# A change to a kernel

A Trainium2 kernel in Tile for eight cores. Each change is traced through the code before it is run; then its result is given, and at the end why.

## The inputs

From the reference program:

~~~python
kernel_name = 'mk_adaln_d1_jaxref_r8_5e3a0b'
~~~

The reference program's inputs, by name, type and shape, before any split over the cores:

~~~text
L0_attn_x: bfloat16 [4, 1024, 128]
L0_attn_W_q: bfloat16 [128, 128]
L0_attn_W_k: bfloat16 [128, 128]
L0_attn_W_v: bfloat16 [128, 128]
L0_attn_W_o: bfloat16 [128, 128]
L0_ffn_sg: bfloat16 [352, 128]
L0_ffn_su: bfloat16 [352, 128]
L0_ffn_sd: bfloat16 [128, 352]
L0_ffn_rg: bfloat16 [7, 352, 128]
L0_ffn_ru: bfloat16 [7, 352, 128]
L0_ffn_rd: bfloat16 [7, 128, 352]
L0_ffn_wr: bfloat16 [7, 128]
L0_ffn_rb: bfloat16 [7]
L0_c: bfloat16 [4, 128]
L0_wmod: bfloat16 [128, 768]
~~~

## The kernel

This version passes the check below.

~~~python
import numpy as np
import ml_dtypes
import concourse.bass as bass
import concourse.tile as tile
from concourse import mybir
BF = mybir.dt.bfloat16
F32 = mybir.dt.float32
I32 = mybir.dt.int32
U32 = mybir.dt.uint32
ALU = mybir.AluOpType
ACT = mybir.ActivationFunctionType
AX = mybir.AxisListType
NT = 22
I_DIM = 352
EPS = 1e-5
def input_shard_spec():
    return {
        "L0_attn_x": (("core_a", "core_b"), None, None),
        "L0_c": (("core_a", "core_b"), None),
    }
def _tables():
    bf = ml_dtypes.bfloat16
    d = 8
    inv = 10000.0 ** (-2.0 * np.arange(4, dtype=np.float64) / d)
    pos = np.arange(1024, dtype=np.float64)
    ang = pos[None, :] * inv[:, None]
    cos = np.cos(ang)
    sin = np.sin(ang)
    ck = np.zeros((128, 1024))
    sk = np.zeros((128, 1024))
    for p in range(128):
        i = (p % 8) // 2
        ck[p] = cos[i]
        sk[p] = -sin[i] if p % 2 == 0 else sin[i]
    tok = np.arange(1792)
    tok = tok // 128 * 128 + tok % 64 * 2 + tok % 128 // 64
    cp_, sp_ = ck[:, tok[:1024]], sk[:, tok[:1024]]
    ktab = np.concatenate([cp_[:, :512], sp_[:, :512], cp_[:, 512:], sp_[:, 512:]], axis=1).astype(bf)
    sc = 1.0 / np.sqrt(8.0)
    qtab = np.zeros((2, 128, 128 + 512 * 2))
    k = np.arange(128)[:, None]
    i = np.arange(64)[None, :]
    j = tok[None, :]
    kk = tok[:128, None]
    mrow = np.zeros((2, 128, 1792))
    for par in range(2):
        mrow[par] = np.where(j <= 2 * k + par + 768, 0.0, -1e30)
        qtab[par, :, 0:64] = np.where(kk <= 2 * i + par, 0.0, -30000.0)
        qtab[par, :, 64:128] = np.where(kk <= 2 * i + par, 1.0, 0.0)
        for g in range(2):
            sl = slice(512 * g + par, 512 * g + 512, 2)
            qtab[par, :, 128 + 512 * g : 384 + 512 * g] = ck[:, sl] * sc
            qtab[par, :, 384 + 512 * g : 640 + 512 * g] = sk[:, sl] * sc
    qtab = qtab.astype(bf)
    cst = np.zeros((128, 128 + 128 + 16 + 8))
    cst[:, 0:128] = np.eye(128)
    for p in range(128):
        cst[p ^ 1, 128 + p] = 1.0
        cst[p, 256 + p // 8] = 1.0
    cst[:, 272:280] = np.arange(8)[None, :]
    return ktab, qtab, cst.astype(bf), mrow.astype(bf)
def kernel(tc, ins, outs):
    nc = tc.nc
    out = outs[0]
    V, S, G, T = nc.vector, nc.scalar, nc.gpsimd, nc.tensor
    ktab_np, qtab_np, cst_np, mrow_np = _tables()
    mrow_d = nc.inline_tensor(mrow_np, name="mrow")
    ktab_d = nc.inline_tensor(ktab_np, name="ktab")
    qtab_d = nc.inline_tensor(qtab_np, name="qtab")
    cst_d = nc.inline_tensor(cst_np, name="cst")
    x_in = ins["L0_attn_x"]
    with (
        tc.sbuf_pool(name="const", bufs=1) as cp,
        tc.sbuf_pool(name="work", bufs=2) as wp,
        tc.sbuf_pool(name="pp", bufs=8) as pp,
        tc.psum_pool(name="acc", bufs=1) as ap,
        tc.psum_pool(name="aux", bufs=1) as xp,
        tc.tile_pool(name="dram", bufs=2, space=bass.MemoryType.DRAM) as dp,
    ):
        NOSYNC = mybir.DependencyInfo(mybir.DependencyClass.NoSync, mybir.DependencyReason.DATA)
        def after(a, b):
            tc.add_manual_dep(a.ins, b.ins.name, NOSYNC, reason="order")
        def aux(shape, dt=F32, name="aux"):
            return xp.tile(shape, dt, tag="aux", name=name)
        zz = cp.tile([128, 288], BF, name="zz")
        V.memset(zz[:], 0.0)
        hp_cm = tc.psum_pool(name="hp", bufs=6)
        hp = hp_cm.__enter__()
        def head(shape, dt=F32, name="head"):
            return hp.tile(shape, dt, tag="hp", name=name)
        wmt = head([128, 512], name="warm")
        def warm(n):
            for _ in range(n):
                T.matmul(wmt[:, 0:256], zz[:, 0:128], zz[:, 0:256], start=True, stop=True)
        with tc.manual_schedule(engines={mybir.EngineType.PE}):
            parp = T.snap(T.partition_id() % 2)
            warm(11)
        xt = cp.tile([128, 2, 2, 2, 128], BF, name="xt")
        xv = x_in[0, :, :].rearrange("(f k p j) d -> f k p j d", f=2, k=2, j=2)
        cst = cp.tile([128, 280], BF, name="cst")
        cT = cp.tile([128, 1], BF, name="cT")
        wmod = cp.tile([128, 768], BF, name="wmod")
        wnat = cp.tile([128, 4, 128], BF, name="wnat")
        ktab = cp.tile([128, 2, 2, 512], BF, name="ktab")
        qtab = cp.tile([128, 1152], BF, name="qtab")
        xq = cp.tile([128, 4, 128], BF, name="xq")
        gT = cp.tile([128, 1, NT * 128], BF, name="gT")
        uT = cp.tile([128, 1, NT * 128], BF, name="uT")
        dnat = cp.tile([128, NT * 128], BF, name="dnat")
        dsc = cp.tile([128, NT * 128], BF, name="dsc")
        dT = cp.tile([128, NT, 128], BF, name="dT")
        usp = cp.tile([128, 12, 128], BF, name="usp")
        wr = cp.tile([16, 128], BF, name="wr")
        rb = cp.tile([128, 8], BF, name="rb")
        epst = cp.tile([128, 1], F32, name="epst")
        V.memset(epst[:], EPS)
        V.memset(wr[:], 0.0)
        V.memset(rb[:], -1e30)
        sp = nc.sync
        S.preload_act_table_set("natural_log_exp_and_others")
        wn = ["L0_attn_W_q", "L0_attn_W_k", "L0_attn_W_v", "L0_attn_W_o"]
        ktv = ktab_d[:, :].rearrange("p (f c t) -> p f c t", f=2, c=2)
        sp.dma_start(out=xt[:, 0], in_=xv[0].rearrange("k p j d -> p k j d"))
        sp.dma_start(out=cT[:], in_=ins["L0_c"][:, :].rearrange("o d -> d o"))
        sp.dma_start(out=cst[:], in_=cst_d[:, :])
        sp.dma_start(out=wnat[:, 1, :], in_=ins[wn[1]][:, :])
        sp.dma_start(out=wmod[:, 0:256], in_=ins["L0_wmod"][:, 0:256])
        sp.dma_start(out=wnat[:, 0, :], in_=ins[wn[0]][:, :])
        sp.dma_start(out=ktab[:, 0, :, :], in_=ktv[:, 0, :, :])
        sp.dma_start(out=wnat[:, 2, :], in_=ins[wn[2]][:, :])
        apar = S.snap(S.partition_id() % 2)
        S.dma_start(out=qtab[:, 0:640], in_=qtab_d[bass.ds(apar, 1), :, 0:640].squeeze(0))
        pid = sp.partition_id()
        par = sp.snap(pid % 2)
        sp.dma_start(out=wmod[:, 256:768], in_=ins["L0_wmod"][:, 256:768])
        sp.dma_start(out=xt[:, 1], in_=xv[1].rearrange("k p j d -> p k j d"))
        sp.dma_start(out=ktab[:, 1, :, :], in_=ktv[:, 1, :, :])
        sp.dma_start(out=qtab[:, 640:1152], in_=qtab_d[bass.ds(par, 1), :, 640:1152].squeeze(0))
        sp.dma_start(out=wnat[:, 3, :], in_=ins[wn[3]][:, :])
        xqv = x_in[0, :, :].rearrange("(b p two) d -> two p b d", two=2, p=128)
        sp.dma_start(out=xq[:], in_=xqv[bass.ds(par, 1), :, :, :].squeeze(0))
        sp.dma_start(out=wr[0:7, :], in_=ins["L0_ffn_wr"][:, :])
        sp.dma_start(out=rb[:, 0:7], in_=ins["L0_ffn_rb"][:].unsqueeze(0).to_broadcast([128, 7]))
        sp.dma_start(out=dnat[:, 0:352], in_=ins["L0_ffn_sd"][:, :])
        sp.dma_start(
            out=dnat[:, 352:2816].rearrange("h (e i) -> h e i", e=7),
            in_=ins["L0_ffn_rd"][:, :, :].rearrange("e h i -> h e i"),
        )
        for t, s_, r_ in ((gT, "L0_ffn_sg", "L0_ffn_rg"), (uT, "L0_ffn_su", "L0_ffn_ru")):
            sp.dma_start_transpose(out=t[:, :, 0:352], in_=ins[s_][:, :])
            sp.dma_start_transpose(out=t[:, :, 352:2816], in_=ins[r_][:, :, :].rearrange("e i h -> (e i) h"))
        ident = cst[:, 0:128]
        perm = cst[:, 128:256]
        hmask = cst[:, 256:272]
        iota8 = cst[:, 272:280]
        mhalf = cp.tile([128, 4], F32, name="mhalf")
        G.memset(mhalf[:], -0.5)
        einv = cp.tile([128, 2], F32, name="einv")
        G.memset(einv[:], float(np.exp(-1.0)))
        hmf = cp.tile([128, 16], F32, name="hmf")
        G.tensor_copy(hmf[:], hmask)
        hmx = cp.tile([128, 16, 256], BF, name="hmx")
        G.tensor_copy(hmx[:], hmask.unsqueeze(2).to_broadcast([128, 16, 256]))
        maskd = qtab[:, 0:64]
        keep = qtab[:, 64:128]
        sg = cp.tile([128, 3], F32, name="sg")
        sc = cp.tile([128, 2], BF, name="sc")
        mod = cp.tile([128, 6], F32, name="mod")
        modc = cp.tile([128, 4], F32, name="modc")
        def mod_part(i0, i1):
            pm = aux([128, 512], name="pm")
            for i in range(i0, i1):
                T.matmul(pm[:, 2 * i : 2 * i + 2], wmod[:, i * 128 : i * 128 + 128], sc[:], start=True, stop=True)
            return pm
        def mod_sum(pm, i0, i1):
            V.tensor_reduce(mod[:, i0:i1], pm[:, 2 * i0 : 2 * i1].rearrange("p (i t) -> p i t", t=2), AX.X, ALU.add)
        pws = [ap.tile([128, 2, 128], BF, tag="acc", name="pw")] + [head([128, 2, 128], BF, name="pw") for _ in range(2)]
        wT = cp.tile([128, 5, 128], BF, name="wT")
        def wtrans(j):
            for i in range(1 if j == 2 else 2):
                T.transpose(pws[j][:, i, :], wnat[:, (1, 0, 2)[j], :], perm if i else ident)
        def wcopy(j):
            n = 1 if j == 2 else 2
            S.activation(wT[:, 2 * j : 2 * j + n, :], pws[j][:, 0:n, :], ACT.Copy)
        hT = cp.tile([128, 1024], BF, name="hT")
        kT = cp.tile([128, 1024], BF, name="kT")
        vau = cp.tile([128, 8, 16, 9], BF, name="vau")
        qm = cp.tile([128, 16, 2, 256], BF, name="qm")
        pz4 = [cp.tile([128, 4, 256], BF, name=f"pz4_{i}") for i in range(3)]
        pz16 = [cp.tile([128, 16, 128], BF, name=f"pz16_{i}") for i in range(2)]
        G.memset(vau[:], 1.0)
        for t in pz4 + pz16:
            G.memset(t[:, :, 0:64], 0.0)
        q3 = [cp.tile([128, 256], BF, name=f"q3_{hf}") for hf in range(2)]
        xh = [cp.tile([128, 4, 128], BF, name=f"xh_{hf}") for hf in range(2)]
        xf = [xt[:, hf].rearrange("p k j d -> p (k j) d") for hf in range(2)]
        mvs = [cp.tile([128, 4, 2], F32, name=f"mv_{hf}") for hf in range(2)]
        rss = [cp.tile([128, 4], F32, name=f"rs_{hf}") for hf in range(2)]
        def stats(hf):
            st = wp.tile([128, 4, 6], F32, name="st")
            for k in range(4):
                V.bn_stats(st[:, k, :], xf[hf][:, k, :])
            for k in range(4):
                V.bn_aggr(mvs[hf][:, k, :], st[:, k, :])
        def xhat(hf, k):
            V.tensor_scalar(xh[hf][:, k, :], xf[hf][:, k, :], mvs[hf][:, k, 0:1], rss[hf][:, k : k + 1], ALU.subtract, ALU.mult)
        def hT_out(hf, k):
            return hT[:, hf * 512 + k * 256 : hf * 512 + k * 256 + 256].rearrange("p (h j t) -> p j h t", h=2, j=2)
        def ptv(a):
            return a.rearrange("p j (h t) -> p j h t", h=2)
        def two(wi, rhs, pa_, pb_):
            T.matmul(pa_, wT[:, wi, :], rhs, start=True, stop=True)
            T.matmul(pb_, wT[:, wi + 1, :], rhs, start=True, stop=True)
        def rope(pa_, pb_, tc_, ts_, dst):
            t1 = wp.tile([128, 256], BF, name="t1")
            t2 = wp.tile([128, 256], BF, name="t2")
            V.tensor_tensor(t1[:], pa_, tc_, ALU.mult)
            V.tensor_tensor(t2[:], pb_, ts_, ALU.mult)
            return V.tensor_tensor(dst, t1[:], t2[:], ALU.add)
        def krhs(hf, k):
            c = hf * 512 + k * 256
            tb = ktab[:, hf, :, k * 256 : k * 256 + 256]
            return hT[:, c : c + 256], tb[:, 0, :], tb[:, 1, :], kT[:, c : c + 256]
        def qrhs(hf):
            o = 128 + 512 * hf
            return hT[:, hf * 512 : hf * 512 + 512].rearrange("p (k j t) -> p k j t", k=4, j=2)[:, :, bass.ds(parp, 1), :].squeeze(2), qtab[:, o : o + 256], qtab[:, o + 256 : o + 512], q3[hf][:]
        def kpart(hf, k):
            pb = aux([128, 2, 256], name="pk")
            r, tc_, ts_, dst = krhs(hf, k)
            two(0, r, pb[:, 0, :], pb[:, 1, :])
            rope(pb[:, 0, :], pb[:, 1, :], tc_, ts_, dst)
        def mask(hf, h, n=1, c=0, w=256):
            if n == 1:
                return V.tensor_scalar(qm[:, h, hf, :], q3[hf][:], hmask[:, h : h + 1], None, ALU.mult)
            return V.tensor_tensor(
                qm[:, h : h + n, hf, c : c + w],
                q3[hf][:, c : c + w].unsqueeze(1).to_broadcast([128, n, w]),
                hmx[:, h : h + n, 0:w],
                ALU.mult,
            )
        def vmm(hf):
            pv = aux([128, 4, 128], name="pv")
            for k in range(4):
                T.matmul(pv[:, k, :], hT[:, hf * 512 + k * 128 : hf * 512 + k * 128 + 128], wT[:, 4, :], start=True, stop=True)
            return vau[:, hf * 4 : hf * 4 + 4, :, 0:8], pv[:].rearrange("p k (h d) -> p k h d", d=8)
        def front0():
            stats(0)
            S.activation(sg[:, 0:1], cT[:], ACT.Exp, scale=-1.0)
            S.activation(sg[:, 1:2], sg[:, 0:1], ACT.Ln, bias=1.0)
            S.activation(sg[:, 2:3], sg[:, 1:2], ACT.Exp, scale=-1.0)
            V.tensor_tensor(sg[:, 0:1], sg[:, 2:3], cT[:], ALU.mult)
            V.tensor_copy(sc[:, 0:1], sg[:, 0:1])
            V.tensor_tensor(sc[:, 1:2], sg[:, 0:1], sc[:, 0:1], ALU.subtract)
            rr = wp.tile([128, 4], F32, name="rr")
            S.activation(rr[:], mvs[0][:, :, 1], ACT.Ln, bias=epst[:, 0:1])
            S.activation(rss[0][:], rr[:], ACT.Exp, scale=-0.5)
            wtrans(0)
            pm = mod_part(0, 2)
            mr = wp.tile([128, 1], F32, name="mr")
            V.scalar_tensor_tensor(mr[:], mvs[0][:, 3, 0:1], -1.0, rss[0][:, 3:4], ALU.mult, ALU.mult)
            S.activation(xh[0][:, 3, :], xf[0][:, 3, :], ACT.Identity, scale=rss[0][:, 3:4], bias=mr[:])
            wcopy(0)
            pts = [head([128, 2, 128], BF, name="pt")[:] for _ in range(2)]
            xhat(0, 0)
            mod_sum(pm, 0, 2)
            xhat(0, 1)
            V.tensor_scalar(modc[:, 0:1], mod[:, 1:2], 1.0, None, ALU.add)
            xhat(0, 2)
            for k in range(4):
                T.transpose(pts[k // 2][:, k % 2, :], xh[0][:, k, :], ident)
                if k == 1:
                    wtrans(1)
                    wcopy(1)
            V.tensor_scalar(hT_out(0, 0), ptv(pts[0]), modc[:, 0:1], mod[:, 0:1], ALU.mult, ALU.add)
            S.activation(hT_out(0, 1), ptv(pts[1]), ACT.Identity, scale=modc[:, 0:1], bias=mod[:, 0:1])
            warm(3)
            pk = [head([128, 256], name="pk")[:] for _ in range(4)]
            kr, kc, ks, kd = krhs(0, 0)
            two(0, kr, pk[0], pk[1])
            warm(1)
            qr, qc, qs, qd = qrhs(0)
            two(2, qr, pk[2], pk[3])
            t = [wp.tile([128, 256], BF, name=f"hr{i}", bufs=1) for i in range(4)]
            V.tensor_tensor(t[0][:], pk[0], kc, ALU.mult)
            wtrans(2)
            S.activation(t[1][:], pk[1], ACT.Copy)
            S.activation(t[3][:], pk[3], ACT.Copy)
            wcopy(2)
            dst, src = vmm(0)
            V.tensor_tensor(t[2][:], pk[2], qc, ALU.mult)
            V.tensor_tensor(t[1][:], t[1][:], ks, ALU.mult)
            V.tensor_tensor(t[3][:], t[3][:], qs, ALU.mult)
            V.tensor_tensor(kd, t[0][:], t[1][:], ALU.add)
            V.tensor_tensor(qd, t[2][:], t[3][:], ALU.add)
            S.activation(qm[:, 3, 0, :], q3[0][:], ACT.Copy, scale=hmf[:, 3:4])
            S.activation(dst, src, ACT.Copy)
            warm(4)
            for h in range(3):
                mask(0, h)
            for h in (4, 8, 12):
                mask(0, h, 4)
        def front1():
            stats(1)
            rr = wp.tile([128, 4], F32, name="rr")
            V.tensor_scalar_add(rr[:], mvs[1][:, :, 1], EPS)
            G.tensor_tensor(rss[1][:], rr[:], mhalf[:], ALU.pow)
            yield
            for k in range(4):
                xhat(1, k)
            yield
            ptb = aux([128, 4, 128], BF, name="pt")
            for k in range(4):
                T.transpose(ptb[:, k, :], xh[1][:, k, :], ident)
            for k in range(2):
                V.tensor_scalar(hT_out(1, k), ptv(ptb[:, 2 * k : 2 * k + 2, :]), modc[:, 0:1], mod[:, 0:1], ALU.mult, ALU.add)
            yield
            pb = aux([128, 2, 256], name="pk")
            r, tc_, ts_, dst = qrhs(1)
            two(2, r, pb[:, 0, :], pb[:, 1, :])
            rope(pb[:, 0, :], pb[:, 1, :], tc_, ts_, dst)
            yield
            for h in (0, 8):
                mask(1, h, 8, 0, 128)
            yield
            kpart(1, 0)
            yield
            dst, src = vmm(1)
            V.tensor_copy(dst, src)
            yield
            for h in (0, 8):
                mask(1, h, 8, 128, 128)
                yield
        cnt = {"z4": 0, "z16": 0}
        last_exp = [None]
        jobs = []
        for seg, (Q0, W, kts) in enumerate(((0, 256, (0, 1, 3, 2)), (256, 128, (0, 1, 2, 4, 5, 3)), (384, 128, (0, 1, 2, 3, 6, 7, 4, 5)))):
            for kt in kts:
                w = W - max(0, 64 * kt - Q0)
                nh = 2 * (512 // w)
                for h0 in range(0, 16, nh):
                    jobs.append((seg, Q0, W, kt, h0, nh, w))
        first = {seg: min(i for i, j in enumerate(jobs) if j[0] == seg) for seg in range(3)}
        accs = {}
        def post(ji):
            seg, Q0, W, kt, h0, nh, w = jobs[ji]
            return 64 * kt >= Q0 and (seg > 0 or w == 64)
        def score(ji):
            seg, Q0, W, kt, h0, nh, w = jobs[ji]
            nb = nh // 2
            g, qo = Q0 // 256, Q0 % 256
            scp = big([128, 2, 512], name="scp")
            diag = 64 * kt >= Q0 and not post(ji)
            bias = []
            for a in range(2 if diag else 0):
                bias.append(T.matmul(
                    scp[:, a, 0 : nb * w].rearrange("p (b c) -> p b c", b=nb)[:, :, 0:64],
                    ident,
                    maskd.unsqueeze(1).to_broadcast([128, nb, 64]),
                    start=True, stop=False, skip_group_check=True,
                ))
            for i in range(nh):
                mm = T.matmul(
                    scp[:, i // nb, (i % nb) * w : (i % nb) * w + w],
                    kT[:, kt * 128 : kt * 128 + 128],
                    qm[:, h0 + i, g, qo + W - w : qo + W],
                    start=not diag, stop=True, skip_group_check=diag,
                )
                if diag:
                    after(mm, bias[i // nb])
            return scp
        def expo(ji, scp):
            seg, Q0, W, kt, h0, nh, w = jobs[ji]
            nb = nh // 2
            odd = (W - w) % 128 == 64
            pad = 64 if odd else 0
            if odd:
                if nh == 4:
                    P = pz4[cnt["z4"] % 3]
                    cnt["z4"] += 1
                else:
                    P = pz16[cnt["z16"] % 2]
                    cnt["z16"] += 1
            else:
                P = pp.tile([128, nh, w], BF, tag="P", name="P")
            last_exp[0] = S.activation(
                P[:, :, pad : pad + w].rearrange("p (a b) c -> p a b c", a=2),
                scp[:, :, 0 : nb * w].rearrange("p a (b c) -> p a b c", b=nb),
                ACT.Exp,
            )
            return P
        def mask_post(ji, P):
            if post(ji):
                seg, Q0, W, kt, h0, nh, w = jobs[ji]
                pad = 64 if (W - w) % 128 == 64 else 0
                pd = P[:, :, pad : pad + 64]
                V.tensor_tensor(pd, pd, keep.unsqueeze(1).to_broadcast([128, nh, 64]), ALU.mult)
        def pv(ji, P):
            seg, Q0, W, kt, h0, nh, w = jobs[ji]
            nblk = W // 128
            if ji == first[seg]:
                accs[seg] = [ap.tile([128, 512], F32, tag="acc", name="acc"), None]
            acc, z0 = accs[seg]
            cb = (W - w) // 128 * 128
            for i in range(nh):
                for b in range(cb // 128, nblk):
                    a0 = b * 144 + (h0 + i) * 9
                    mm = T.matmul(
                        acc[:, a0 : a0 + 9],
                        P[:, i, 128 * b - cb : 128 * b - cb + 128],
                        vau[:, kt, h0 + i, :],
                        start=z0 is None, stop=False, skip_group_check=True,
                    )
                    if z0 is None:
                        accs[seg][1] = z0 = mm
                    else:
                        after(mm, z0)
        def attention(hooks):
            N = len(jobs)
            sc = {0: score(0), 1: score(1)}
            Ps = {}
            for ji in range(N + 1):
                if ji < N:
                    Ps[ji] = expo(ji, sc.pop(ji))
                    if ji + 2 < N:
                        sc[ji + 2] = score(ji + 2)
                for jo in sorted(Ps):
                    if jo <= ji - 1 - (2 * post(jo) or jo == first[jobs[jo][0]]) or (jo < ji and ji == N) or (jo < ji and jobs[ji][0] != jobs[jo][0]):
                        pv(jo, Ps.pop(jo))
                for h in hooks.get(ji, ()):
                    h()
                if ji < N:
                    mask_post(ji, Ps[ji])
        wrT = cp.tile([128, 8], F32, name="wrT")
        woT = cp.tile([128, 1, 128], BF, name="woT")
        identf = cp.tile([128, 128], F32, name="identf")
        wrbs = []
        def late_mod():
            mod_sum(mod_part(2, 6), 2, 6)
            G.tensor_scalar(modc[:, 1:2], mod[:, 4:5], 1.0, None, ALU.add)
            gs = cp.tile([128, 2], F32, name="gs")
            gg = cp.tile([128, 2], F32, name="gg")
            gv = mod[:].rearrange("p (a b) -> p a b", b=3)[:, :, 2]
            G.tensor_scalar(gs[:], gv, 0.0, 2.0, ALU.is_ge, ALU.mult)
            G.tensor_scalar(gs[:], gs[:], -1.0, None, ALU.add)
            G.tensor_tensor(gg[:], gs[:], gv, ALU.mult)
            G.tensor_scalar(gg[:], gg[:], 0.25, None, ALU.max)
            G.tensor_tensor(modc[:, 2:4], gg[:], gs[:], ALU.mult)
            wos = cp.tile([128, 128], BF, name="wos")
            G.tensor_scalar(wos[:], wnat[:, 3, :], modc[:, 2:3], None, ALU.mult)
            sp.dma_start_transpose(out=woT[:], in_=wos[:])
            G.tensor_copy(identf[:], ident)
            wrb = cp.tile([128, 1, 16], BF, name="wrb")
            sp.dma_start_transpose(out=wrb[:], in_=wr[:])
            wrbs.append(wrb)
        def late_u():
            G.memset(usp[:], 0.0)
            for i, (t, o) in enumerate(((2, 96), (5, 64), (8, 32), (13, 96), (16, 64), (19, 32))):
                G.tensor_copy(usp[:, 2 * i, 0:o], uT[:, 0, t * 128 : t * 128 + o])
                G.tensor_copy(usp[:, 2 * i + 1, o:128], uT[:, 0, t * 128 + o : t * 128 + 128])
        def late_d():
            V.tensor_copy(wrT[:], wrbs[0][:, 0, 0:8])
            V.tensor_scalar(dsc[:], dnat[:], modc[:, 3:4], None, ALU.mult)
            sp.dma_start_transpose(out=dT[:], in_=dsc[:])
        res = {}
        x1a = cp.tile([128, 4, 128], F32, name="x1a")
        h2a = cp.tile([128, 4, 128], BF, name="h2a")
        h2wa = cp.tile([128, 7, 4, 128], BF, name="h2wa")
        oa = cp.tile([128, 4, 16, 8], BF, name="oa")
        wall = cp.tile([128, 7, 384], BF, name="wall")
        wstr = cp.tile([128, 6, 512], BF, name="wstr")
        def norm(acc, u0, nb):
            av = acc[:, 0 : nb * 144].rearrange("p (b h e) -> p b h e", b=nb, e=9)
            rec = wp.tile([128, nb, 16], F32, name="rec")
            V.reciprocal(rec[:], av[:, :, :, 8])
            V.tensor_tensor(oa[:, u0 : u0 + nb], av[:, :, :, 0:8], rec[:].unsqueeze(3).to_broadcast([128, nb, 16, 8]), ALU.mult)
        def chain(u0, nb, late=False, dyn=False):
            bs = range(nb)
            us = bass.ds(u0, 1) if dyn else slice(u0, u0 + nb)
            o, x1, h2, h2w, xq_ = oa[:, us], x1a[:, us], h2a[:, us], h2wa[:, :, us], xq[:, us]
            po = aux([128, nb, 128], BF, name="po")
            for b in bs:
                T.transpose(po[:, b, :], o[:, b, :, :].rearrange("p h d -> p (h d)"), ident)
            oT = wp.tile([128, nb, 128], BF, name="oT")
            V.tensor_copy(oT[:], po[:])
            yield
            pa = aux([128, nb, 128], name="pa")
            for b in bs:
                T.matmul(pa[:, b, :], oT[:, b, :], woT[:, 0, :], start=True, stop=True)
            V.tensor_tensor(x1, pa[:], xq_, ALU.add)
            st = wp.tile([128, nb, 6], F32, name="st2")
            mv = wp.tile([128, nb, 2], F32, name="mv2")
            ve = wp.tile([128, nb], F32, name="ve2")
            for b in bs:
                V.bn_stats(st[:, b, :], x1[:, b, :])
            for b in bs:
                V.bn_aggr(mv[:, b, :], st[:, b, :])
            V.tensor_scalar_add(ve[:], mv[:, :, 1], EPS)
            y = wp.tile([128, nb], F32, name="y2")
            G.tensor_tensor(y[:], ve[:], mhalf[:, 0:nb], ALU.pow)
            yield
            xh = wp.tile([128, nb, 128], F32, name="xh2")
            for b in bs:
                V.tensor_scalar(xh[:, b, :], x1[:, b, :], mv[:, b, 0:1], y[:, b : b + 1], ALU.subtract, ALU.mult)
            yield
            p2 = aux([128, nb, 128], F32, name="p2")
            for b in bs:
                T.transpose(p2[:, b, :], xh[:, b, :], identf[:])
            h2f = wp.tile([128, nb, 128], F32, name="h2f")
            V.tensor_scalar(h2f[:], p2[:], modc[:, 1:2], mod[:, 3:4], ALU.mult, ALU.add)
            V.tensor_scalar(h2, p2[:], modc[:, 1:2], mod[:, 3:4], ALU.mult, ALU.add)
            yield
            pl = aux([128, nb, 8], name="pl")
            for b in bs:
                T.matmul(pl[:, b, :], h2f[:, b, :], wrT[:], start=True, stop=True)
            lg = wp.tile([128, nb, 8], F32, name="lg")
            V.tensor_tensor(lg[:], pl[:], rb[:].unsqueeze(1).to_broadcast([128, nb, 8]), ALU.add)
            m8 = wp.tile([128, nb, 8], F32, name="m8")
            i8 = wp.tile([128, nb, 8], U32, name="i8")
            for b in bs:
                V.max(m8[:, b, :], lg[:, b, :])
            dl = wp.tile([128, nb], F32, name="dl")
            V.tensor_tensor(dl[:], m8[:, :, 0], m8[:, :, 1], ALU.subtract)
            th = wp.tile([128, nb], F32, name="th")
            if not late:
                G.tensor_tensor(th[:], einv[:, 0:nb], dl[:], ALU.pow)
            for b in bs:
                V.max_index(i8[:, b, :], m8[:, b, :], lg[:, b, :])
            idf = wp.tile([128, nb, 2], F32, name="idf")
            V.tensor_copy(idf[:], i8[:, :, 0:2])
            yield
            ws = wp.tile([128, nb, 2], F32, name="ws")
            if not late:
                V.tensor_scalar_add(dl[:], th[:], 1.0)
                V.reciprocal(ws[:, :, 0], dl[:])
                V.tensor_tensor(ws[:, :, 1], ws[:, :, 0], th[:], ALU.mult)
            else:
                S.activation(th[:], dl[:], ACT.Tanh, scale=0.5)
                G.tensor_scalar(ws[:, :, 0], th[:], 0.5, 0.5, ALU.mult, ALU.add)
                G.tensor_scalar(ws[:, :, 1], th[:], -0.5, 0.5, ALU.mult, ALU.add)
            wa = wp.tile([128, nb, 8], F32, name="wa")
            wb = wp.tile([128, nb, 8], F32, name="wb")
            wt = wp.tile([128, nb, 8], BF, name="wt")
            E = G if late else V
            for b in bs:
                E.tensor_scalar(wa[:, b, :], iota8, idf[:, b, 0:1], ws[:, b, 0:1], ALU.is_equal, ALU.mult)
                E.tensor_scalar(wb[:, b, :], iota8, idf[:, b, 1:2], ws[:, b, 1:2], ALU.is_equal, ALU.mult)
            E.tensor_tensor(wt[:, :, 1:8], wa[:, :, 0:7], wb[:, :, 0:7], ALU.add)
            if not late:
                E.memset(wt[:, :, 0:1], 1.0)
                yield
                pw = aux([8, nb, 128], BF, name="pwt")
                for b in bs:
                    T.transpose(pw[:, b, :], wt[:, b, :], ident)
                wtT = wp.tile([8, nb * 128], BF, name="wtT")
                V.tensor_copy(wtT[:], pw[:].rearrange("e b t -> e (b t)"))
                dw = dp.tile([8, nb * 128], BF, name="dw")
                sp.dma_start(out=dw[:], in_=wtT[:])
                c0, n = (0, 128) if dyn else (u0 * 128, nb * 128)
                dst = wp.tile([128, 6, 128], BF, name="wtmp", bufs=1) if dyn else wstr
                if not dyn:
                    sp.dma_start(out=wall[:, :, c0 : c0 + n], in_=dw[1:8, :].unsqueeze(0).to_broadcast([128, 7, n]))
                for k, o_ in enumerate((96, 64, 32)):
                    for p0, p1, e in ((0, o_, k), (o_, 128, k + 1)):
                        sp.dma_start(
                            out=dst[p0:p1, k : k + 4 : 3, c0 : c0 + n],
                            in_=dw[e : e + 5 : 4, :].unsqueeze(0).to_broadcast([p1 - p0, 2, n]),
                        )
                if dyn:
                    V.tensor_copy(wstr[:].rearrange("p s (u t) -> p u s t", t=128)[:, us].squeeze(1), dst[:])
                else:
                    yield
                    for e0, e1 in ((0, 1), (1, 3), (3, 5), (5, 7)):
                        if e0 == 3:
                            yield
                        G.tensor_tensor(h2w[:, e0:e1], wall[:, e0:e1, c0 : c0 + n].rearrange("p e (b t) -> p e b t", b=nb), h2.unsqueeze(1).to_broadcast([128, e1 - e0, nb, 128]), ALU.mult)
            for e0 in range(0, 7 if late or dyn else 0, 8 // nb):
                yield
                ne = min(8 // nb, 7 - e0)
                pb = aux([128, 8 // nb, nb, 128], BF, name="pb")
                for e in range(ne):
                    for b in bs:
                        T.transpose(pb[:, e, b, :], wt[:, b, e0 + e + 1 : e0 + e + 2].to_broadcast([128, 128]), ident)
                V.tensor_tensor(
                    h2w[:, e0 : e0 + ne],
                    pb[:, 0:ne],
                    h2.unsqueeze(1).to_broadcast([128, ne, nb, 128]),
                    ALU.mult,
                )
            yield
        straddle = {t: i for i, t in enumerate((2, 5, 8, 13, 16, 19))}
        def up(dst, t, u0, n):
            nb = n // 128
            h2 = h2a[:, u0 : u0 + nb].rearrange("p b t -> p (b t)")
            h2w = h2wa[:, :, u0 : u0 + nb].rearrange("p e b t -> p e (b t)")
            e = t * 128 // I_DIM
            ps = [(e, uT[:, 0, t * 128 : t * 128 + 128])]
            if t in straddle and u0 < 3:
                ps = [(0, ps[0][1])]
            elif t in straddle:
                i = straddle[t]
                ps = [(e, usp[:, 2 * i, :]), (e + 1, usp[:, 2 * i + 1, :])]
            p = None
            for k, (e, w_) in enumerate(ps):
                r = h2 if e == 0 else h2w[:, e - 1, :]
                mm = T.matmul(dst, w_, r, start=(k == 0), stop=(k == len(ps) - 1))
                if p is not None:
                    after(mm, p)
                p = mm
        def gu(ts, u0, cols, ns):
            n = len(ts)
            ps = big([128, 2, n, cols], name="gu")
            h2 = h2a[:, u0 : u0 + cols // 128].rearrange("p b t -> p (b t)")
            for i, t in enumerate(ts):
                T.matmul(ps[:, 0, i, :], gT[:, 0, t * 128 : t * 128 + 128], h2, start=True, stop=True)
            for i, t in enumerate(ts):
                up(ps[:, 1, i, :], t, u0, cols)
            return ps
        def glu(ps, ts, u0, cols, ns, copy):
            n = len(ts)
            sl = wp.tile([128, n, cols], BF, tag="sl", name="sl", bufs=4)
            S.activation(sl[:], ps[:, 0], ACT.Silu)
            if ns:
                s0 = straddle[ts[0]]
                V.tensor_tensor(sl[:, 0:ns], sl[:, 0:ns], wstr[:, s0 : s0 + ns, u0 * 128 : u0 * 128 + cols], ALU.mult)
            hm = wp.tile([128, n, cols], BF, tag="hm", name="hm", bufs=5)
            src = ps[:, 1]
            if copy:
                ub = wp.tile([128, n, cols], BF, tag="ub", name="ub", bufs=3)
                S.activation(ub[:], src, ACT.Copy)
                src = ub[:]
            V.tensor_tensor(hm[:], src, sl[:], ALU.mult)
            return hm
        chunks = [(ts, 0, 256, 2 * (ts[0] in (2, 8, 16))) for ts in ((0,), (1, 3), (2, 5), (4, 6), (7, 9), (8, 13), (10, 11), (12, 14), (16, 19), (15, 17), (18, 20), (21,))]
        chunks += [(ts, 2, 128, ns) for ts, ns in (((0, 1, 3, 4), 0), ((2, 5, 8, 13), 4), ((6, 7, 9, 10), 0), ((16, 19, 11, 12), 2), ((14, 15, 17, 18), 0), ((20, 21), 0))]
        chunks += [(tuple(range(t, min(t + 4, NT))), 3, 128, 0) for t in range(0, NT, 4)]
        copies = {i for i, c in enumerate(chunks) if c[3]} | {4, 7, 10, 14, 17, 19}
        pre = []
        def ffn(hooks):
            acc = ap.tile([128, 512], F32, tag="acc", name="dn")
            z = [None]
            hms = {}
            def down(i):
                ts, u, cols, ns = chunks[i]
                hm = hms.pop(i)
                for k, t in enumerate(ts):
                    for b in range(cols // 128):
                        a0 = (u + b) * 128
                        mm = T.matmul(acc[:, a0 : a0 + 128], hm[:, k, b * 128 : b * 128 + 128], dT[:, t, :], start=z[0] is None, stop=False, skip_group_check=True)
                        if z[0] is None:
                            z[0] = mm
                        else:
                            after(mm, z[0])
                if ts[-1] == NT - 1:
                    w = cols // 128
                    y = wp.tile([128, cols], BF, name=f"y{u}")
                    V.tensor_tensor(y[:], acc[:, u * 128 : u * 128 + cols], x1a[:, u : u + w].rearrange("p b d -> p (b d)"), ALU.add)
                    for b in range(w):
                        send(u + b, y[:, b * 128 : b * 128 + 128])
            for i, (ts, u, cols, ns) in enumerate(chunks):
                hms[i] = glu(pre[i], ts, u, cols, ns, i in copies)
                for h in hooks.get(i, ()):
                    h()
                if len(pre) < len(chunks):
                    pre.append(gu(*chunks[len(pre)]))
                for j in sorted(hms):
                    if j < i or (u < 3 and not ns):
                        down(j)
            down(len(chunks) - 1)
        ov = out[:, :, :].rearrange("b (q p two) d -> q p b two d", q=4, p=128, two=2)
        def send(q, y):
            ev = cp.tile([128, 8, 128], BF, name=f"every{q}")
            with tc.collective(replica_groups=[list(range(8))], shared_outs=[ev[:]], sems=1) as cc:
                (recv,) = cc.sems
                cc.remote_dma_broadcast_einops(ev[:], y, remote_sem=recv, repeat="R p d -> S p R d")
                cc.wait_inc(recv, 16, acquire=[ev[:]])
            nc.sync.dma_start(out=ov[q], in_=ev[:].rearrange("p (b two) d -> p b two d", two=2))
        ENG = {mybir.EngineType.PE, mybir.EngineType.Activation}
        ENG = ENG | {mybir.EngineType.DVE}
        DV = {mybir.EngineType.DVE, mybir.EngineType.Pool}
        m1 = tc.manual_schedule(engines=(ENG - DV) | {mybir.EngineType.Pool})
        m1.__enter__()
        m2 = tc.manual_schedule(engines=ENG | DV)
        m2.__enter__()
        front0()
        f1 = front1()
        def step():
            next(f1, None)
        hp_cm.__exit__(None, None, None)
        sc_pool_cm = tc.psum_pool(name="scp", bufs=3, reuse_waits="tile")
        bp = sc_pool_cm.__enter__()
        def big(shape, dt=F32, name="big"):
            return bp.tile(shape, dt, tag="big", name=name)
        def drain(gen):
            for _ in gen or ():
                pass
        flag = cp.tile([1, 1], I32, name="flag")
        onesf = cp.tile([16, 1], F32, name="onesf")
        G.memset(onesf[:], 1.0)
        sq = cp.tile([128, 1536], BF, name="sq")
        def squares():
            V.tensor_tensor(sq[:, 0:256], q3[0][:], q3[0][:], ALU.mult)
            V.tensor_tensor(sq[:, 256:512], q3[1][:], q3[1][:], ALU.mult)
            V.tensor_tensor(sq[:, 512:1024], kT[:, 0:512], kT[:, 0:512], ALU.mult)
        def squares2():
            V.tensor_tensor(sq[:, 1024:1536], kT[:, 512:1024], kT[:, 512:1024], ALU.mult)
        def guard():
            ps = aux([128, 12, 16], name="ps")
            for i in range(12):
                T.matmul(ps[:, i, :], sq[:, i * 128 : i * 128 + 128], hmask, start=True, stop=True)
            nm = cp.tile([128, 2, 16], F32, name="nmx")
            pv = ps[:].rearrange("p t h -> p h t")
            V.tensor_reduce(nm[:, 0, :], pv[:, :, 0:4], AX.X, ALU.max)
            V.tensor_reduce(nm[:, 1, :], pv[:, :, 4:12], AX.X, ALU.max)
            yield
            pt = aux([16, 2, 128], name="pnt")
            for i in range(2):
                T.transpose(pt[:, i, :], nm[:, i, :], identf[:])
            mq = cp.tile([16, 4], F32, name="mq")
            V.tensor_reduce(mq[:, 0:2], pt[:], AX.X, ALU.max)
            V.tensor_tensor(mq[:, 2:3], mq[:, 0:1], mq[:, 1:2], ALU.mult)
            V.tensor_scalar(mq[:, 3:4], mq[:, 2:3], 75.0 * 75.0, None, ALU.is_le)
            yield
            pc = aux([1, 1], name="pc")
            T.matmul(pc[:], mq[:, 3:4], onesf[:], start=True, stop=True)
            V.tensor_copy(flag[:], pc[:])
        gd = guard()
        def slow():
            bm = wp.tile([128, 1792], BF, name="bm", bufs=1)
            sp.dma_start(out=bm[:], in_=mrow_d[bass.ds(par, 1)].squeeze(0))
            qf = qm[:].rearrange("p h g c -> p (h g c)")
            with tc.For_i(0, 4) as u:
                with tc.For_i(0, 16) as h:
                    off = h * 512 + u * 128
                    ss = wp.tile([128, 1024], F32, name="ss", bufs=1)
                    for c in (0, 512):
                        sc_ = aux([128, 512], name="ssc")
                        T.matmul(sc_[:], qf[:, bass.ds(off, 128)], kT[:, c : c + 512], start=True, stop=True)
                        V.tensor_tensor(ss[:, c : c + 512], sc_[:], bm[:, bass.ds(768 + c - u * 256, 512)], ALU.add)
                    nm = wp.tile([128, 2], F32, name="nm", bufs=1)
                    V.tensor_reduce(nm[:, 0:1], ss[:], AX.X, ALU.max)
                    V.tensor_scalar(nm[:, 1:2], nm[:, 0:1], -1.0, None, ALU.mult)
                    pr = wp.tile([128, 1024], BF, name="pr", bufs=1)
                    S.activation(pr[:], ss[:], ACT.Exp, bias=nm[:, 1:2])
                    pt = aux([128, 1024], BF, name="spt")
                    for c in range(0, 1024, 128):
                        T.transpose(pt[:, c : c + 128], pr[:, c : c + 128], ident)
                    pts = wp.tile([128, 1024], BF, name="pts", bufs=1)
                    V.tensor_copy(pts[:], pt[:])
                    so = aux([128, 9], name="so")
                    for kt in range(8):
                        T.matmul(so[:], pts[:, kt * 128 : kt * 128 + 128], vau[:, kt, bass.ds(h, 1), :].squeeze(1), start=(kt == 0), stop=(kt == 7))
                    V.reciprocal(nm[:, 0:1], so[:, 8:9])
                    V.tensor_scalar(oa[:, bass.ds(u, 1), bass.ds(h, 1), :].rearrange("p a b d -> p (a b d)"), so[:, 0:8], nm[:, 0:1], None, ALU.mult)
                drain(chain(u, 1, dyn=True))
        ch = {}
        def start(seg, u0, nb):
            norm(accs[seg][0], u0, nb)
            if seg < 2:
                ch[seg] = chain(u0, nb)
        def c0():
            next(ch[0], None)
        def c1():
            next(ch[1], None)
        def gs():
            next(gd, None)
        okv = []
        def fpre():
            pre.append(gu(*chunks[len(pre)]))
        def c2():
            next(ch[2], None)
        def load():
            okv.append(nc.values_load(flag[0:1, 0:1]))
        b1, b2, N = first[1], first[2], len(jobs)
        hooks = {
            0: [step],
            1: [lambda: kpart(0, 1)],
            2: [late_mod],
            3: [step],
            4: [step],
            5: [step],
            6: [step],
            7: [step, late_u],
            8: [squares],
            9: [step],
            b1: [lambda: start(0, 0, 2)],
            b1 + 1: [late_d],
            b1 + 2: [c0],
            b1 + 3: [c0, step],
            b1 + 4: [lambda: kpart(1, 1)],
            b1 + 6: [c0, step],
            b1 + 8: [c0],
            b1 + 10: [c0, squares2],
            b2: [lambda: start(1, 2, 1)],
            b2 + 1: [c0],
            b2 + 2: [c1],
            b2 + 3: [c0],
            b2 + 4: [c1],
            b2 + 5: [gs],
            b2 + 6: [c0, c1],
            b2 + 7: [gs],
            b2 + 8: [c1],
            b2 + 10: [gs],
            b2 + 11: [c1],
            b2 + 13: [c1, load, c0, fpre],
            N: [lambda: start(2, 3, 1), c1, fpre, fpre],
        }
        attention(hooks)
        drain(ch[0])
        drain(f1)
        drain(gd)
        m2.__exit__(None, None, None)
        with tc.If(okv[0] < 16):
            slow()
        ch[2] = chain(3, 1, late=True)
        ffn({1: [c2], 3: [c2], 5: [c1, c1], 6: [c2], 7: [c2], 9: [c2], 11: [c2], 13: [c2]})
        drain(ch[1])
        drain(ch[2])
        m1.__exit__(None, None, None)
        sc_pool_cm.__exit__(None, None, None)
~~~

## The check

Each version is built for the chip and then run in the instruction-level simulator with its race detector on. The run must end, and the outputs must be finite and agree with the reference within bounds. A version can fail by a data race, a semaphore race, a deadlock, NaN or inf, wrong values, a read of memory that it has not written, or a refusal by the build. The simulator fills memory that was never written with NaN and refuses most reads of bytes that still belong to an earlier tile. Tile gives a tile its slot at its first write; tiles of one tag take their slots in the order in which the code first writes them, while other ready work may be reordered; a deadlock over slots is found when the kernel is built.

## Change 1, to the kernel above

~~~diff
--- before.py
+++ after.py
@@ -608,7 +608,10 @@
                 p = mm
         def gu(ts, u0, cols, ns):
             n = len(ts)
-            ps = big([128, 2, n, cols], name="gu")
+            if ts == (0,):
+                ps = ap.tile([128, 2, n, cols], F32, tag="acc", name="gu0")
+            else:
+                ps = big([128, 2, n, cols], name="gu")
             h2 = h2a[:, u0 : u0 + cols // 128].rearrange("p b t -> p (b t)")
             for i, t in enumerate(ts):
                 T.matmul(ps[:, 0, i, :], gT[:, 0, t * 128 : t * 128 + 128], h2, start=True, stop=True)
@@ -630,18 +633,20 @@
                 src = ub[:]
             V.tensor_tensor(hm[:], src, sl[:], ALU.mult)
             return hm
-        chunks = [(ts, 0, 256, 2 * (ts[0] in (2, 8, 16))) for ts in ((0,), (1, 3), (2, 5), (4, 6), (7, 9), (8, 13), (10, 11), (12, 14), (16, 19), (15, 17), (18, 20), (21,))]
+        chunks = [(ts, 0, 256, 2 * (ts in ((2, 5), (8, 13), (16, 19)))) for ts in ((0,), (1,), (3, 4), (2, 5), (6, 7), (9, 10), (8, 13), (11, 12), (14, 15), (16, 19), (17, 18), (20, 21))]
         chunks += [(ts, 2, 128, ns) for ts, ns in (((0, 1, 3, 4), 0), ((2, 5, 8, 13), 4), ((6, 7, 9, 10), 0), ((16, 19, 11, 12), 2), ((14, 15, 17, 18), 0), ((20, 21), 0))]
         chunks += [(tuple(range(t, min(t + 4, NT))), 3, 128, 0) for t in range(0, NT, 4)]
         copies = {i for i, c in enumerate(chunks) if c[3]} | {4, 7, 10, 14, 17, 19}
-        pre = []
+        pre = {}
         def ffn(hooks):
-            acc = ap.tile([128, 512], F32, tag="acc", name="dn")
-            z = [None]
+            z, dn = [None], []
             hms = {}
             def down(i):
                 ts, u, cols, ns = chunks[i]
                 hm = hms.pop(i)
+                if not dn:
+                    dn.append(ap.tile([128, 512], F32, tag="acc", name="dn"))
+                acc = dn[0]
                 for k, t in enumerate(ts):
                     for b in range(cols // 128):
                         a0 = (u + b) * 128
@@ -660,8 +665,8 @@
                 hms[i] = glu(pre[i], ts, u, cols, ns, i in copies)
                 for h in hooks.get(i, ()):
                     h()
-                if len(pre) < len(chunks):
-                    pre.append(gu(*chunks[len(pre)]))
+                if i + 3 < len(chunks) and i + 3 not in pre:
+                    fpre(i + 3)
                 for j in sorted(hms):
                     if j < i or (u < 3 and not ns):
                         down(j)
@@ -764,8 +769,8 @@
         def gs():
             next(gd, None)
         okv = []
-        def fpre():
-            pre.append(gu(*chunks[len(pre)]))
+        def fpre(i):
+            pre[i] = gu(*chunks[i])
         def c2():
             next(ch[2], None)
         def load():
@@ -801,8 +806,8 @@
             b2 + 8: [c1],
             b2 + 10: [gs],
             b2 + 11: [c1],
-            b2 + 13: [c1, load, c0, fpre],
-            N: [lambda: start(2, 3, 1), c1, fpre, fpre],
+            b2 + 13: [c1, load, c0, lambda: fpre(1)],
+            N: [lambda: start(2, 3, 1), c1, lambda: fpre(2), lambda: fpre(0), lambda: fpre(3)],
         }
         attention(hooks)
         drain(ch[0])
~~~

### Trace

1. Hunks in order.
 - `gu`: for `ts == (0,)` the PSUM tile comes from `ap`, tag "acc" (bufs=1), not from tag "big" (bufs=3, two banks a slot).
 - `chunks`: the twelve u0=0 groups are regrouped; the ns test compares whole tuples; `copies` follows.
 - `pre` becomes a dict; `dn` is created in the first `down`.
 - The loop prefetches `i + 3` if absent.
 - `fpre` takes an index.
 - Hooks: `fpre(1)` at b2+13; `fpre(2)`, `fpre(0)`, `fpre(3)` at N.

2. Job counts. Segment 0: kt 0 gives 4 jobs, kt 1 (w=192, nb=2, nh=4) 4, kt 3 (w=64) 1, kt 2 (w=128) 2, so 11. Segment 1: 2·5+1=11. Segment 2: 2·7+1=15. Hence b1=11, b2=22, N=37, b2+13=35.

3. Slots of "big". Scores 34, 35, 36 are the last three. `score(36)` is issued at ji=34, so at ji=35 no score follows. `fpre(1)` then takes the slot of 34, whose reader `expo(34)` is already in the ACT stream. At N, `fpre(2)` takes 35's and `fpre(3)` takes 36's, both read by emitted expos. Three tiles in three slots; chunk 0 stands outside, so the fourth prefetch does not oversubscribe the tag.

4. Tag "acc" with one slot: pw, acc of segments 0, 1, 2, then gu0, then dn. gu0 is [128,2,1,256] F32: 2·256·4 = 2048 bytes, exactly one bank. Is segment 2's accumulator finished before gu0 writes? At ji=N the condition `(jo < ji and ji == N)` emits every leftover `pv` before the hooks, and the first N hook is `start(2, 3, 1)`, whose `norm` holds the last reads. `fpre(0)` comes two hooks later, so its slot wait points at instructions already queued on DVE that depend only on those `pv` matmuls. No cycle.

5. dn against gu0. Iteration 0: `glu(pre[0], ...)` emits Silu on `ps[:, 0]` and the DVE multiply on `ps[:, 1]`; chunk 0 is not in `copies`. Then `3 in pre`, so no gu. Then `down(0)` (u=0, ns=0, so at once) creates dn. Its first matmul must wait for gu0's reads, and it needs `hm` from that same multiply anyway. PE has nothing ahead of it that depends on dn. Could dn be first written before gu0, swapping the order in the tag? gu0's matmuls are traced in the N hooks, before `ffn`, so no.

6. has_written in that bank. gu0's two matmuls each use `start=True, stop=True`; the second clears bits for the bank but leaves the first half's data, as the Trainium skill's PSUM page says, and neither half accumulates (t=0 is not in `straddle`). dn's first matmul has start=True, which clears the bits gu0 set; the others have start=False and `after(mm, z[0])`. They overwrite, then add. Columns 0:512 are therefore sound.

7. Does the group check refuse gu0? Segment 2's accumulator was never given stop=True, and gu0's matmuls do not set `skip_group_check`. They belong to another tile and open with start=True. The printed lines do not show what the check records for matmuls that skipped it, and the Trainium skill does not say. This stays a residual risk, not a finding.

8. Bank conflicts in gu0. Both halves lie in one bank, so Silu must not overlap the up matmul, nor the DVE read overlap Silu. The DVE multiply reads `sl`, which Silu writes, so those two are ordered. Silu against the PE write is a same-bank, same-tensor pair that Tile orders; the old chunk 0 had this very 2 KiB layout in one bank. Chunk 1 has it now too.

9. Coverage. 0; 1; 3,4; 2,5; 6,7; 9,10; 8,13; 11,12; 14,15; 16,19; 17,18; 20,21: twenty-two distinct tiles, twelve groups, so indices 12 to 23 keep their meaning and the `ffn` hooks still line up. The last group ends in 21, so `ts[-1] == NT - 1` triggers `send` at index 11 once all of chunks 0 to 11 are down: chunk 9 has ns=2 and is put off, but `j < i` takes it at i=10.

10. Straddles. (2,5), (8,13), (16,19) keep both tiles straddling, `s0` = 0, 2, 4, each slice two wide in `wstr`. No straddling tile sits in another u0=0 group, so none loses its weight. Tiles 3 and 4 start at 384 and 512 and end at 511 and 639, inside expert slot 1 (352 to 703). The other pairs go through `e = t * 128 // I_DIM` per tile.

11. Are prefetch operands written in time? chain(0,2): the fourth `next` writes h2, the seventh issues the `wstr` DMAs, the eighth writes h2w[0:3], the ninth the rest. c0 calls: b1+2, +3, +6, +8, +10, b2+1, +3, +6, +13; the ninth is at job 35, listed before `fpre(1)`. Chunk 1 reads h2 only; chunk 2 reads h2w[0], traced at b2+6; chunk 3 reads h2, since straddling with u0<3 selects e=0. All writes precede the reads in trace order.

12. Steady loop. Iteration 1: glu(1), then fpre(4) into chunk 1's slot, its readers just emitted. Iteration 10: fpre(13) reuses chunk 10's. Iteration 20: fpre(23), the last of 24; 21 to 23 fetch none. `pre[i]` always exists. Chunk 12 is built at i=9, after the two c1 at hook 5 (c1 calls: six by b2+13, the seventh at N, eight and nine here), so h2w for u=2 exists. Chunk 18 is built at i=15, after the seventh c2 at 13. That lookahead equals the old one.

13. Rings in `wp`: `copies` now holds {3,6,9,13,15} plus the fixed set. `ub` (3), `sl` (4), `hm` (5) see at most two undrained chunks in `hms`; no growth. New operands are the same engines on PSUM and SBUF, legal.

14. `slow()` sits after the prefetches. If taken, prefetched u0=0 chunks would be stale, but chunks 0 to 2 already were in the passing kernel, so the checked inputs do not take it. It uses only tag "aux" in PSUM, so gu0 survives the If.

15. Weighing. No ordering gap, slot cycle or missing value turned up. The riskiest access is gu0 in the single "acc" slot between `norm` of segment 2 and dn; it is closed by `lambda: start(2, 3, 1)` standing first in the N hooks and by `down(0)` following `glu(0)`. The unshown group check is the remaining doubt. The forecast is a pass.

Verdict before the run: it passes the check (chance of passing: 83 in 100).

### Result

The version passed the check.

## Why change 1 passed

A near version deadlocked:

~~~text
concourse.bass_interp.DeadlockException: Deadlock detected!
Tile ssc_1397 (needed by I-1369, BassTileConditionalBlock from kernel.py::812) is waiting for a slot of tag 'aux' of pool 'aux' (bufs=1); all of that tag's slots are held by gu_1360.
If the tiles on a line above must be live at the same time, raise bufs= for their tag or give some of them another tag.
Core 0, ins I-1502, InstActivation from kernel.py::621 deadlocked waiting for instruction I-1369, BassTileConditionalBlock from kernel.py::812 to start in instruction I-1502
[cut]
~~~

From that version to this one:

~~~diff
--- before.py
+++ after.py
@@ -609,5 +609,8 @@
         def gu(ts, u0, cols, ns):
             n = len(ts)
-            ps = (aux if ts == (0,) else big)([128, 2, n, cols], name="gu")
+            if ts == (0,):
+                ps = ap.tile([128, 2, n, cols], F32, tag="acc", name="gu0")
+            else:
+                ps = big([128, 2, n, cols], name="gu")
             h2 = h2a[:, u0 : u0 + cols // 128].rearrange("p b t -> p (b t)")
             for i, t in enumerate(ts):
@@ -637,10 +640,12 @@
         pre = {}
         def ffn(hooks):
-            acc = ap.tile([128, 512], F32, tag="acc", name="dn")
-            z = [None]
+            z, dn = [None], []
             hms = {}
             def down(i):
                 ts, u, cols, ns = chunks[i]
                 hm = hms.pop(i)
+                if not dn:
+                    dn.append(ap.tile([128, 512], F32, tag="acc", name="dn"))
+                acc = dn[0]
                 for k, t in enumerate(ts):
                     for b in range(cols // 128):
@@ -661,6 +666,6 @@
                 for h in hooks.get(i, ()):
                     h()
-                if len(pre) < len(chunks):
-                    fpre(len(pre))
+                if i + 3 < len(chunks) and i + 3 not in pre:
+                    fpre(i + 3)
                 for j in sorted(hms):
                     if j < i or (u < 3 and not ns):
~~~

The easiest place to break is the PSUM slot that prefetched chunk 0 holds across `tc.If(okv[0] < 16)`. `lambda: fpre(0)` writes it before the block, and its readers, Silu and the multiply in `glu`, come after it in `ffn`.

Every PSUM tile of `slow()`, including those of its `chain(u, 1, dyn=True)`, uses tag 'aux' with `bufs=1`. The block is built whichever arm runs. The near version took chunk 0 from `aux`, and its message states the result: `ssc_1397`, needed by I-1369, waits for the slot held by `gu_1360`, while activation I-1502 waits for I-1369. That activation is likely chunk 0's Silu.

Here `ps = ap.tile([128, 2, n, cols], F32, tag="acc", name="gu0")` removes that edge, since nothing inside the block asks for "acc". Both neighbours in that slot are safe. Segment 2's accumulator is last read by `norm` in `start(2, 3, 1)`, traced before `fpre(0)`. `dn` is first written in `down(0)`, after `glu(0)`, whose product it consumes.

The rule comes from the message and the code: a tile whose reader has to wait for a block, as the activation does here, must not hold the only slot that another tile in the block needs.

On a chip. No chip run of this version is shown, and a pass in the simulator leaves that open.

The trace in hindsight. The forecast was right. Step 14 decided it, with "It uses only tag "aux" in PSUM, so gu0 survives the If"; steps 4 and 5 close the neighbours in "acc". Step 15 ranks the "acc" neighbours as the riskiest access and leaves the If out.

Step 4 is false in "`fpre(0)` comes two hooks later": it is three places after `start(2, 3, 1)`, with two hooks between.

Step 14's "so the checked inputs do not take it" is a guess, since the slow arm also computes a softmax; no run shown tells which arm ran.

The pass settles step 7's doubt: the simulator accepted gu0 after an accumulator left without `stop=True`.

To carry over. When a PSUM tile is written before a conditional block and read after it, check that no tile inside the block needs the slot it holds, even if the arm is rarely taken.
